# A change to a kernel

A Trainium2 kernel in raw Bass. Each change is traced through the code before it is run; then its result is given, and at the end why.

## The inputs

From the reference program:

~~~python
kernel_name = 'mk_xattn_ffn_d1_seqx_r8_371e19'
~~~

The reference program's inputs, by name, type and shape:

~~~text
x: float32 [32, 64, 128]
ctx_1024: float32 [32, 64, 128]
L0_xattn_Wq: float32 [128, 128]
L0_xattn_bq: float32 [128]
L0_xattn_Wk: float32 [128, 128]
L0_xattn_bk: float32 [128]
L0_xattn_Wv: float32 [128, 128]
L0_xattn_bv: float32 [128]
L0_ffn_gate_w: float32 [128, 8]
L0_ffn_gate_b: float32 [8]
L0_ffn_w1: float32 [8, 128, 1024]
L0_ffn_b1: float32 [8, 1024]
L0_ffn_w2: float32 [8, 512, 128]
L0_ffn_b2: float32 [8, 128]
~~~

## The kernel

This version passes the check below. Parts that the changes do not touch are left out, as marked.

~~~python
from contextlib import ExitStack
import numpy as np
import concourse.bass as bass
from concourse import mybir
F32 = mybir.dt.float32
F32R = mybir.dt.float32r
BF16 = mybir.dt.bfloat16
I32 = mybir.dt.int32
ALU = mybir.AluOpType
ACT = mybir.ActivationFunctionType
AX = mybir.AxisListType.X
P = 128
BATCH, SEQ, D = 32, 64, 128
TOK = BATCH * SEQ
NT = TOK // P
G = NT // 2
SLOTS = SEQ // 2
E = 8
FF = 512
FC = FF // P
CH = 2
XT = 256
MAX_TILES = (CH * TOK - E) // XT + E
HALVES = XT // P
AHEAD = 3
NCOL = HALVES * (MAX_TILES + AHEAD)
HOT_STARTS = (0, NT // 4, NT // 2, NT - NT // 4, NT - NT // 8)
HOT_PARTS = tuple(zip(HOT_STARTS, HOT_STARTS[1:] + (NT,)))
QUAD = D // 4
TURNS = (range(0, 4), range(4, 8), range(8, 12), range(12, 14), range(14, NT))
NEG = -3.0e38
LN_EPS = 1e-5
BACK = ((0, 3), (3, 8), (8, 13), (13, NT))
LOGISTIC_R, LOGISTIC_N = 3.9, 10
_W = [("ident", 128), ("fwd", 2 * 128), ("alt", 2 * 2), ("wave", 1), ("dc", 3 * 128),
      ("inv", 2 * 3 * 128), ("tri", 128), ("ones", 128), ("iota", 128), ("pcol", CH),
      ("rev", E), ("steps", E), ("reset", E * NT), ("dummy", NCOL)]
COL, _at = {}, 0
for _name, _n in _W:
    COL[_name] = (_at, _at + _n)
    _at += _n
NCONST = _at
NFIRST = COL["inv"][0]
FROM_RE = {(0, 0, 0): (0, 1), (0, 0, 1): (2, 1), (1, 0, 0): (2, -1), (1, 0, 1): (0, 1),
           (0, 1, 0): (1, 1), (0, 1, 1): (3, 1), (1, 1, 0): (3, 1), (1, 1, 1): (1, -1)}
FROM_IM = {(0, 0, 0): (1, -1), (0, 0, 1): (3, -1), (1, 0, 0): (3, -1), (1, 0, 1): (1, 1),
           (0, 1, 0): (0, 1), (0, 1, 1): (2, 1), (1, 1, 0): (2, -1), (1, 1, 1): (0, 1)}
def constants():
    sig = lambda v: 1.0 / (1.0 + np.exp(-v))
    decay, base = 0.1, 0.5
    dop, ser, nor = ((1 - decay) * base + decay * sig(v) for v in (0.7, 0.8, 0.6))
    mem_scale = 0.4 * dop + 0.3 * ser + 0.3 * nor
    c = np.zeros((P, NCONST), np.float64)
    def put(name, v):
        c[:, COL[name][0]:COL[name][1]] = np.asarray(v, np.float64).reshape(P, -1)
    s, k = np.arange(SEQ), np.arange(SLOTS)
# ... lines 57 to 81 left out
    put("wave", np.tile(1.0 + 0.1 * wave, 2))
# ... lines 83 to 85 left out
    put("iota", np.tile(np.arange(P), (P, 1)))
    put("pcol", np.arange(P)[:, None] + P * np.arange(CH)[None, :])
    put("rev", np.tile(E - np.arange(E), (P, 1)))
    put("steps", np.tile(XT * np.arange(E), (P, 1)))
    reset = np.ones((P, E, NT))
    reset[:, :, 0] = 0
    put("reset", reset)
# ... lines 93 to 102 left out
class Steps:
    def __init__(self, eng, sem):
        self.eng, self.sem, self.n, self.base = eng, sem, 0, 0
    def done(self, ins):
        ins.then_inc(self.sem, 1)
        self.n += 1
    def settle(self):
        self.eng.wait_ge(self.sem, self.base + self.n)
    def enter(self, at, per_body):
        self.start, self.per_body = self.n, per_body
        self.base, self.n = self.start + at * per_body, 0
    def leave(self, times):
        assert self.n == self.per_body, (self.n, self.per_body)
        self.base, self.n = 0, self.start + times * self.per_body
def build(nc, x, ctx_in, wq, bq, wk, bk, wv, bv, gate_w, gate_b, w1, b1, w2, b2, cst, nyq, out, mem_scale):
    xn_dram = nc.dram_tensor("xn_rows", [TOK, D], F32, kind="Internal").ap()
    y_rows = CH * TOK + P * NCOL
    y_dram = nc.dram_tensor("y_rows", [y_rows, D], F32, kind="Internal").ap()
    tiles = lambda ap: ap.rearrange("(t p) d -> p t d", p=P)
    x_t, ctx_t, out_t, xn_t = tiles(x), tiles(ctx_in), tiles(out), tiles(xn_dram)
    with ExitStack() as ctx:
        def sb(name, shape, dt=F32):
            return ctx.enter_context(nc.sbuf_tensor(name, shape, dt))
        def sem(name):
            return ctx.enter_context(nc.semaphore(name))
        const = sb("const", [P, NCONST])
# ... lines 129 to 148 left out
        w1_spare = sb("w1_spare", [P, 2, 2 * FF])
# ... lines 150 to 153 left out
        b2_sb = sb("b2_sb", [P, E, D])
# ... lines 155 to 157 left out
        spec = sb("spec", [P, 2, 2, 2, P])
# ... lines 159 to 176 left out
        chosen = sb("chosen", [P, E, NT])
        ranks = sb("ranks", [P, E, NT])
        slot_e = sb("slot_e", [P, E, NT])
        ex = sb("ex", [P, 10, E])
        ex2 = sb("ex2", [P, E, E])
        rowsum = sb("rowsum", [P, E], BF16)
        tri_b = sb("tri_b", [P, P], BF16)
        ones_b = sb("ones_b", [P, P], BF16)
        bounds = sb("bounds", [P, E], I32)
        slot = sb("slot", [P, CH * NT])
# ... lines 187 to 192 left out
        hot_val = shared_b[:].bitcast(BF16).rearrange("p (n a c) -> p n a c", a=2, c=NCOL)
        by_choice = lambda ap: ap.rearrange("p (j t) a c -> p j t a c", j=CH)
        row = sb("row", [P, 6, NCOL])
        lists_all = sb("lists_all", [P, MAX_TILES + 2 * AHEAD, 2, HALVES], I32)
        taken, taken_a = sb("taken", [1, 2]), sb("taken_a", [1, 1])
        lists_now = sb("lists_now", [P, 2, 2, HALVES], I32)
        xg, y_sb = spec[:, 0], spec[:, 1]
        xT_hi = sb("xT_hi", [P, XT], F32R)
        xT_lo = sb("xT_lo", [P, XT], F32R)
        act, silu = prod1, prod2
        x_now = sb("x_now", [P, HALVES, D])
# ... lines 204 to 206 left out
        bank = ctx.enter_context(nc.psum_tensor("bank", [P, 8, 512], F32))
        def C(name, rows=P):
            return const[0:rows, COL[name][0]:COL[name][1]]
        def sums_from(m2, s):
            n0 = m2[:, 0].rearrange("p q (c d) -> p q c d", d=QUAD)
            n1 = m2[:, 1].rearrange("p q (c d) -> p q c d", d=QUAD)
            add = s.rearrange("p (q r d) -> p q r d", q=2, d=QUAD)[:, :, 0:5:4]
            sub = s[:, 3 * QUAD:9 * QUAD].rearrange("p (q r d) -> p q r d", q=2, d=QUAD)[:, :, 0:3:2]
            return (add, n0[:, :, ::-1], n1), (sub, n0[:, ::-1, ::-1], n1[:, ::-1])
        const_in, rest_in, ctx_in_s, w_in, small_in = (sem(n) for n in ("const_in", "rest_in", "ctx_in", "w_in", "small_in"))
# ... lines 217 to 235 left out
        gap_ready, gap_exp, rowsum_ready, counted, bounds_ready, hot_hi_ready, hot_p_ready, hot_c_ready, hots_ready, listed, rows_ready = (
            sem(n) for n in ("gap_ready", "gap_exp", "rowsum_ready", "counted", "bounds_ready", "hot_hi_ready", "hot_p_ready", "hot_c_ready", "hots_ready",
                             "listed", "rows_ready"))
        gathered = [[sem(f"gathered{par}{h}") for h in range(HALVES)] for par in range(2)]
        scattered = [[sem(f"scattered{par}{h}") for h in range(HALVES)] for par in range(2)]
        x_moved, xT_turned, xT_hi_ready, xT_ready, up_done, silu_ready, act_ready, down_done, y_ready = (
            sem(n) for n in ("x_moved", "xT_turned", "xT_hi_ready", "xT_ready", "up_done", "silu_ready", "act_ready", "down_done", "y_ready"))
        lists_taken = sem("lists_taken")
# ... lines 244 to 247 left out
        def _(sp):
            for c in range(2):
                sp.dma_start(x_sb[:, 8 * c:8 * c + 8, :], x_t[:, 8 * c:8 * c + 8, :]).then_inc(x_in[c], 16)
            sp.dma_start(ctx_sb[:], ctx_t).then_inc(ctx_in_s, 16)
            sp.wait_ge(x_in[1], 16)
            sp.dma_start(w1_pair[0], w1[0:2].rearrange("e d h -> d e h")).then_inc(w1_in[0], 16)
            sp.dma_start(const[:, NFIRST:], cst[:, NFIRST:]).then_inc(rest_in, 16)
            sp.wait_ge(padded, 3)
            sp.dma_start(nyq_inv[0:BATCH, :], nyq).then_inc(nyq_in, 16)
            def load_w1(i):
                sp.dma_start(w1_pair[i], w1[2 * i:2 * i + 2].rearrange("e d h -> d e h")).then_inc(w1_in[i], 16)
            load_w1(1)
            sp.dma_start(b2_sb[:].rearrange("p e d -> p (e d)"),
                         b2.rearrange("e d -> (e d)").partition_broadcast(P)).then_inc(small_in, 16)
            sp.dma_start(w2_sb[:], w2.rearrange("e (c f) d -> f (e c) d", f=P)).then_inc(w2_in, 16)
            sp.wait_ge(x1_ready, G)
            load_w1(2)
            for c in range(4):
                sp.wait_ge(xn_ready, 4 * (c + 1))
                sp.dma_start(xn_t[:, 4 * c:4 * c + 4, :], q_sb[:, 4 * c:4 * c + 4, :]).then_inc(xn_out, 16)
            sp.wait_ge(xn_out, 64)
            load_w1(3)
            sp.wait_ge(bounds_ready, 1)
            last = sp.value_load(bounds[0:1, E - 1:E], min_val=E, max_val=MAX_TILES)
            for h in range(HALVES):
                sp.wait_ge(scattered[0][h], ((last + 1) // 2) * 16 + 16)
                sp.wait_ge(scattered[1][h], (last // 2) * 16 + 32)
            sp.wait_ge(w1_ready, E)
            y_back = y_dram[0:CH * TOK].rearrange("(p t j) d -> p t j d", t=NT, j=CH)
            for c, (first, end) in enumerate(BACK):
                sp.dma_start(y_in[:, first:end], y_back[:, first:end]).then_inc(y_in_s[c], 16)
            for c, (first, end) in enumerate(BACK):
                sp.wait_ge(res_ready, c + 1)
                sp.dma_start(out_t[:, first:end, :], res[:, first:end, :]).then_inc(out_done, 16)
            sp.wait_ge(out_done, 64)
        @block.scalar
        def _(a):
            a.dma_start(const[:, 0:NFIRST], cst[:, 0:NFIRST]).then_inc(const_in, 16)
            for i, w in enumerate((wq, wk, wv)):
                a.dma_start(w_raw[:, i, :], w).then_inc(w_in, 16)
            for i, b in enumerate((bq, bk, bv)):
                a.dma_start(bias_col[:, i:i + 1], b.unsqueeze(1)).then_inc(bias_in, 16)
            a.dma_start(b1_rows[:], b1.rearrange("e (c f) -> (e c) f", f=P)).then_inc(b1_in, 16)
            a.dma_start(gw_sb[:], gate_w).then_inc(small_in, 16)
            a.dma_start(gb_sb[:, 0, :], gate_b.partition_broadcast(P)).then_inc(small_in, 16)
            a.wait_ge(var_ready, 1)
            nc.scalar.activation(tok[:, 3, :], tok[:, 2, :], ACT.Sqrt).then_inc(sd_ready, 1)
            nc.scalar.activation(tok[:, 6, :], tok[:, 1, :], ACT.Sqrt, scale=float(D)).then_inc(sd_ready, 1)
            nc.scalar.activation(taken_a[:], tok[0:1, 2, 0:1], ACT.Exp)
            a.wait_ge(norm_ready, 1)
# ... lines 298 to 300 left out
            def to_basis(m, table):
                for (r, ri, c), (part, sign) in table.items():
                    at = r * 128 + ri * 64 + c * QUAD
                    nc.scalar.activation(basis[:, :, m, at:at + QUAD], turned[:, :, part * QUAD:(part + 1) * QUAD],
                                         ACT.Copy, scale=float(sign)).then_inc(basis_ready, 1)
            to_basis(0, FROM_RE)
            to_basis(1, FROM_IM)
            def high_part(e):
                if e % 2 == 0:
                    a.wait_ge(w1_in[e // 2], 16)
                nc.scalar.activation(w1_hi[:, e, :], w1_pair[e // 2][:, e % 2, :], ACT.Copy).then_inc(w1_hi_ready, 1)
            a.wait_ge(scale_ready, 1)
            def normalise(tiles):
                for t in tiles:
                    nc.scalar.activation(q_sb[:, t, :], x_sb[:, t, :], ACT.Identity,
                                         bias=tok[:, 10, t:t + 1], scale=tok[:, 9, t:t + 1]).then_inc(q_ready, 1)
            def keep_spectra(g, par):
                a.wait_ge(dft_done, g + 1)
                nc.scalar.activation(spec[:, par].rearrange("p s r n -> p (s r n)"), bank[:, par, :],
                                     ACT.Copy).then_inc(spec_ready, 1)
            def keep_q(g, par):
                a.wait_ge(qk_done, g + 1)
                nc.scalar.activation(q_basis[:, par, :], bank[:, 2 + par, 0:256], ACT.Copy).then_inc(q_basis_ready, 1)
# ... lines 324 to 345 left out
            def keep_x1T(n, tiles):
                a.wait_ge(x1_turned, n)
                k = len(tiles)
                nc.scalar.activation(x1T[:, tiles[0]:tiles[0] + k, :].rearrange("p t n -> p (t n)"),
                                     bank[:, x1T_bank(tiles[0]), 0:k * P], ACT.Copy).then_inc(x1T_ready, 1)
# ... lines 351 to 370 left out
            def keep_xT_hi(n):
                a.wait_ge(xT_turned, n + 1)
                nc.scalar.activation(xT_hi[:], bank[:, 4, 0:XT], ACT.Copy).then_inc(xT_hi_ready, 1)
# ... lines 374 to 391 left out
        def _(v):
            st = Steps(v, v_step)
            def op(fn, *args, **kw):
                if st.n:
                    st.settle()
                st.done(fn(*args, **kw))
            tt, ts, stt, cp = nc.vector.tensor_tensor, nc.vector.tensor_scalar, nc.vector.scalar_tensor_tensor, nc.vector.tensor_copy
            def ln_moments(part):
                me, mo, ve, vo = (stats[:, part, j] for j in (1, 4, 2, 5))
                st.done(tt(tok[:, 0, part], me, mo, ALU.add))
                st.done(tt(tok[:, 1, part], me, mo, ALU.subtract))
                st.done(tt(tok[:, 2, part], ve, vo, ALU.add))
                st.settle()
                st.done(ts(tok[:, 0, part], tok[:, 0, part], 0.5, None, ALU.mult))
                st.done(tt(tok[:, 1, part], tok[:, 1, part], tok[:, 1, part], ALU.mult))
                op(stt, tok[:, 1, part], tok[:, 1, part], D / 4.0, tok[:, 2, part], ALU.mult, ALU.add)
                st.settle()
                st.done(ts(tok[:, 2, part], tok[:, 1, part], 1.0 / D, LN_EPS, ALU.mult, ALU.add))
                return ts(tok[:, 1, part], tok[:, 1, part], 1.0 / D, None, ALU.mult)
            def ln_rstd(part):
                st.done(nc.vector.reciprocal(tok[:, 4, part], tok[:, 3, part]))
                op(tt, tok[:, 5, part], tok[:, 4, part], tok[:, 4, part], ALU.mult)
                op(tt, tok[:, 5, part], tok[:, 5, part], tok[:, 2, part], ALU.mult)
                op(ts, tok[:, 5, part], tok[:, 5, part], -0.5, 1.5, ALU.mult, ALU.add)
                op(tt, tok[:, 4, part], tok[:, 4, part], tok[:, 5, part], ALU.mult)
# ... lines 417 to 452 left out
            def low_part(e):
                if e < 2:
                    v.wait_ge(w1_first_hi, e + 1)
                else:
                    v.wait_ge(w1_hi_ready, e - 1)
                tt(w1_lo[:, e, :], w1_pair[e // 2][:, e % 2, :], w1_hi[:, e, :].bitcast(F32), ALU.subtract).then_inc(w1_ready, 1)
# ... lines 459 to 465 left out
            def multiply(left, right, prod, rows=P):
                n = prod.shape[1]
                for j in range(2):
                    l = left[:, :, j * QUAD:(j + 1) * QUAD].unsqueeze(2).to_broadcast([rows, n, 4, QUAD])
                    r = right[:, 128 * j:128 * j + 128].rearrange("p (m c) -> p m c", c=QUAD).unsqueeze(
                        1).to_broadcast([rows, n, 4, QUAD])
                    o = prod[:, :, 128 * j:128 * j + 128].rearrange("p n (m c) -> p n m c", c=QUAD)
                    last = tt(o, l, r, ALU.mult)
                return last
            def combine(half, dst):
                h = half[:].rearrange("p (i q) n -> p i q n", i=2)
                st.done(tt(dst[:, :, 0, :], h[:, :, 0, 0:64], h[:, :, 1, 64:128], ALU.subtract))
                st.done(tt(dst[:, :, 1, :], h[:, :, 0, 64:128], h[:, :, 1, 0:64], ALU.add))
            def residual(g, par):
                v.wait_ge(att_done, g + 1)
                pair = bass.ds(2 * g, 2)
                tt(x1_sb[:, pair, :], x_sb[:, pair, :], bank[:, 6 + par, 0:256].rearrange("p (t d) -> p t d", t=2),
                   ALU.add).then_inc(x1_ready, 1)
            def residual_stats(g):
                v.wait_ge(x1_ready, g + 1)
                for j in range(2):
                    st.done(nc.vector.bn_stats(stats[:, bass.ds(2 * g + j, 1), :], x1_sb[:, bass.ds(2 * g + j, 1), :]))
            def add_halves(prod, half):
                st.done(tt(half[:], prod[:, :, 0:128], prod[:, :, 128:256], ALU.add))
# ... lines 490 to 511 left out
            def combine_n(dst):
                st.done(tt(half_n[:], prod_n[:, :, 0:128], prod_n[:, :, 128:256], ALU.add))
                st.settle()
                tt(dst[:, 0, :], half_n[:, 0, 0:64], half_n[:, 1, 64:128], ALU.subtract).then_inc(nyq_sums, 1)
                tt(dst[:, 1, :], half_n[:, 0, 64:128], half_n[:, 1, 0:64], ALU.add).then_inc(nyq_sums, 1)
# ... lines 517 to 520 left out
            def nyquist_v():
                v.wait_ge(nyq_sums, 2)
                st.done(multiply(mat_n, bank[0:BATCH, 7, 128:384], prod_n, BATCH))
# ... lines 524 to 562 left out
            def choose(src, best, onehot):
                op(nc.vector.tensor_reduce, best, src, AX, ALU.max)
                op(tt, rt[:, 0], src, over_e(best), ALU.is_equal)
                op(tt, rt[:, 1], rt[:, 0], rev, ALU.mult)
                op(nc.vector.tensor_reduce, tok[:, 14, :], rt[:, 1], AX, ALU.max)
                op(tt, onehot, rev, over_e(tok[:, 14, :]), ALU.is_equal)
# ... lines 569 to 573 left out
            st.done(tt(chosen[:], by_e(hot[:, 0]), by_e(hot[:, 1]), ALU.add))
            tt(tok[:, 12, :], tok[:, 15, :], tok[:, 11, :], ALU.subtract).then_inc(gap_ready, 1)
            op(nc.vector.tensor_tensor_scan, ranks[:].rearrange("p e t -> p (e t)"), C("reset"),
               chosen[:].rearrange("p e t -> p (e t)"), 0.0, ALU.mult, ALU.add)
            st.settle()
            cp(rowsum[:], ranks[:, :, NT - 1]).then_inc(rowsum_ready, 1)
            v.wait_ge(counted, 1)
            op(cp, ex[:, 0, :], bank[:, 3, E:2 * E])
            op(tt, ex2[:], ex[:, 0, :].unsqueeze(2).to_broadcast([P, E, E]),
               C("steps").unsqueeze(1).to_broadcast([P, E, E]), ALU.is_gt)
            op(nc.vector.tensor_reduce, ex[:, 1, :], ex2[:], AX, ALU.add)
            op(ts, ex[:, 1, :], ex[:, 1, :], 1.0, None, ALU.max)
            op(nc.vector.tensor_tensor_scan, ex[:, 2, :], C("ones")[:, 0:E], ex[:, 1, :], 0.0, ALU.mult, ALU.add)
            op(tt, ex[:, 3, :], ex[:, 2, :], ex[:, 1, :], ALU.subtract)
            cp(bounds[:], ex[:, 2, :]).then_inc(bounds_ready, 1)
            op(stt, ex[:, 4, :], ex[:, 3, :], float(XT), bank[:, 3, 0:E], ALU.mult, ALU.add)
            op(tt, slot_e[:], ranks[:], chosen[:], ALU.subtract)
            op(tt, slot_e[:], slot_e[:], ex[:, 4, :].unsqueeze(2).to_broadcast([P, E, NT]), ALU.add)
            st.settle()
# ... lines 593 to 603 left out
            for j in range(CH):
                n = slice(j * NT, (j + 1) * NT)
                shape_hi = [P, NT, NCOL]
                tt(hot_hi[:, n], iota_b[:, 0:NCOL].unsqueeze(1).to_broadcast(shape_hi),
                   slot_f[:, 0, n].unsqueeze(2).to_broadcast(shape_hi), ALU.is_equal).then_inc(hot_hi_ready, 1)
            slot_lo = slot_f[:, 1, :].rearrange("p (j t) -> p j t", j=CH)
            for first, end in HOT_PARTS:
                shape_lo = [P, CH, end - first, P]
                tt(hot_lo.rearrange("p (j t) q -> p j t q", j=CH)[:, :, first:end],
                   iota_b[:].unsqueeze(1).unsqueeze(1).to_broadcast(shape_lo),
                   slot_lo[:, :, first:end].unsqueeze(3).to_broadcast(shape_lo), ALU.is_equal).then_inc(hots_ready, 1)
            by_tile = lambda ap: ap.rearrange("p (t h) -> p t h", h=HALVES)
            v.wait_ge(listed, 1)
            op(cp, row[:, 5, :], bank[:, 7, 0:NCOL])
            st.settle()
            st.done(stt(row[:, 0, :], bank[:, 7, NCOL:2 * NCOL], float(P), row[:, 5, :], ALU.mult, ALU.add))
            st.done(ts(row[:, 3, :], row[:, 5, :], float(P), float(-P), ALU.is_ge, ALU.mult))
            op(stt, row[:, 4, :], row[:, 0, :], float(-P), row[:, 3, :], ALU.add, ALU.add)
            st.done(stt(row[:, 1, :], bank[:, 7, NCOL:2 * NCOL], 0.0, C("dummy"), ALU.is_equal, ALU.mult))
            st.settle()
            ts(lists_all[:, 0:MAX_TILES + AHEAD, 0, :], by_tile(row[:, 4, :]), 0.0, None, ALU.max).then_inc(rows_ready, 1)
            op(ts, row[:, 5, :], row[:, 5, :], float(NT), -1.0, ALU.mult, ALU.add)
            op(tt, row[:, 5, :], row[:, 5, :], bank[:, 7, NCOL:2 * NCOL], ALU.add)
            op(stt, row[:, 2, :], row[:, 3, :], (CH * NT - 1.0 / P) / CH, row[:, 5, :], ALU.mult, ALU.add)
            st.settle()
            stt(lists_all[:, AHEAD:, 1, :], by_tile(row[:, 2, :]), float(CH), by_tile(row[:, 1, :]), ALU.mult, ALU.add).then_inc(rows_ready, 1)
            def keep_xT(n):
                v.wait_ge(xT_hi_ready, n + 1)
                tt(xT_lo[:], bank[:, 4, 0:XT], xT_hi[:].bitcast(F32), ALU.subtract).then_inc(xT_ready, 1)
            def move_x(n):
                cp(x_now[:], xg[:, bass.ds(n % 2, 1)].rearrange("p o h d -> p (o h) d")).then_inc(x_moved, 1)
            def end_of(e):
                return v.value_load(bounds[0:1, e:e + 1], min_val=e + 1, max_val=MAX_TILES)
            v.wait_ge(bounds_ready, 1)
            ends = [end_of(0), end_of(1)]
            v.wait_ge(w1_ready, 2)
            for e in range(2, 4):
                low_part(e)
            for h in range(HALVES):
                v.wait_ge(gathered[0][h], 16)
            move_x(0)
            keep_xT(0)
            for h in range(HALVES):
                v.wait_ge(gathered[1][h], 16)
            move_x(1)
            ends.append(end_of(2))
            for e in range(E):
                with v.Fori(ends[e - 1] if e else 0, ends[e]) as t:
                    v.wait_ge(down_done, t + 1)
                    for c in range(FC):
                        v.wait_ge(silu_ready, FC * t + c + 1)
                        stt(act[:, c, :], bank[:, c, 0:XT], b1_col[:, e * 2 * FC + c:e * 2 * FC + c + 1],
                            silu[:, c, :], ALU.add, ALU.mult).then_inc(act_ready, 1)
                    keep_xT(t + 1)
                    v.wait_ge(down_done, t + 2)
                    for h in range(HALVES):
                        v.wait_ge(scattered[0][h], (t // 2) * 16 + 16)
                        v.wait_ge(scattered[1][h], ((t + 1) // 2) * 16 + 16)
                    tt(y_sb[:, bass.ds(t % 2, 1)].rearrange("p o h d -> p (o h) d"), bank[:, 5:7, 0:D],
                       b2_sb[:, e:e + 1, :].to_broadcast([P, HALVES, D]), ALU.add).then_inc(y_ready, 1)
                    for h in range(HALVES):
                        v.wait_ge(gathered[0][h], (t // 2) * 16 + 32)
                        v.wait_ge(gathered[1][h], ((t + 1) // 2) * 16 + 16)
                    move_x(t + 2)
                if e < 4:
                    low_part(e + 4)
                if e + 3 < E:
                    ends.append(end_of(e + 3))
            v.wait_ge(gap_exp, 1)
            op(ts, tok[:, 5, :], tok[:, 13, :], 1.0, None, ALU.add)
            op(nc.vector.reciprocal, tok[:, 6, :], tok[:, 5, :])
# ... lines 675 to 677 left out
            for c, (first, end) in enumerate(BACK):
# ... lines 679 to 681 left out
                st.settle()
                v.wait_ge(second_ready, end)
                tt(res[:, first:end, :], res[:, first:end, :], y_in[:, first:end, 1, :], ALU.add).then_inc(res_ready, 1)
        @block.gpsimd
        def _(p):
# ... lines 687 to 689 left out
            copy = nc.gpsimd.tensor_copy
            def chain(fn, *args):
                if st.n:
                    st.settle()
                st.done(fn(*args))
# ... lines 695 to 697 left out
            st.settle()
            tt(bias_part[:, 6:9], bias_rest[:], bias_part[:, 3:6], ALU.subtract).then_inc(bias_split, 1)
            def finish(g, par):
                h = half2[:].rearrange("p (i q) n -> p i q n", i=2)
                p.wait_ge(prod2_ready, g + 1)
                tt(half2[:], prod2[:, :, 0:128], prod2[:, :, 128:256], ALU.add).then_inc(half2_ready, 1)
                p.wait_ge(half2_ready, g + 1)
                st.done(tt(mat2[:, :, 0, :], h[:, :, 0, 0:64], h[:, :, 1, 64:128], ALU.subtract))
                st.done(tt(mat2[:, :, 1, :], h[:, :, 0, 64:128], h[:, :, 1, 0:64], ALU.add))
                st.settle()
                if g >= 2:
                    p.wait_ge(att_done, g - 1)
                (o, n0, n1), (o2, m0, m1) = sums_from(mat2, sums[:, par])
                st.done(tt(o, n0, n1, ALU.add))
                tt(o2, m0, m1, ALU.subtract).then_inc(sums_ready, 1)
                st.settle()
            for g in range(G - 1):
                finish(g, g % 2)
            for n, (par, h) in enumerate((par, h) for par, h in ((0, 0), (0, 1), (1, 0), (1, 1), (1, 0), (1, 1))):
                at = CH * TOK + P * HALVES * MAX_TILES + 32 * n
                p.dma_start(y_dram[at:at + 32], const[0:32, 0:D]).then_inc(scattered[par][h], 16)
            p.wait_ge(bounds_ready, 1)
            last = p.value_load(bounds[0:1, E - 1:E], min_val=E, max_val=MAX_TILES)
            p.wait_ge(rows_ready, 1)
            def take_waits(cell):
                tt(taken[:, cell:cell + 1], C("pcol", 1)[:, 0:1], C("pcol", 1)[:, 0:1], ALU.add)
            def gather(par, offsets):
                for h in range(HALVES):
                    nc.gpsimd.indirect_dma_start(
                        out=xg[:, par, h, :], out_offset=None, in_=xn_dram,
                        in_offset=bass.IndirectOffsetOnAxis(ap=offsets[:, h:h + 1], axis=0)).then_inc(gathered[par][h], 16)
            def take_lists(t, par, pair):
                p.wait_ge(x_moved, t + 2)
                for h in range(HALVES):
                    p.wait_ge(scattered[par][h], 16 * pair + 16 * (1 + par))
                nc.gpsimd.tensor_copy(lists_now[:, par], lists_all[:, bass.ds(t + AHEAD, 1)].rearrange(
                    "p o k h -> p (o k) h")).then_inc(lists_taken, 1)
                p.wait_ge(lists_taken, t + 1)
            def scatter(t, par):
                p.wait_ge(y_ready, t + 2)
                take_waits(1)
                for h in range(HALVES):
                    nc.gpsimd.indirect_dma_start(
                        out=y_dram, out_offset=bass.IndirectOffsetOnAxis(ap=lists_now[:, par, 1, h:h + 1], axis=0),
                        in_=y_sb[:, par, h, :], in_offset=None).then_inc(scattered[par][h], 16)
            p.wait_ge(xn_out, 64)
            gather(0, lists_all[:, 0, 0])
            gather(1, lists_all[:, 1, 0])
            p.wait_ge(x_moved, 1)
            gather(0, lists_all[:, 2, 0])
            p.wait_ge(rows_ready, 2)
            with p.Fori(0, last // 2) as i:
                for par in range(2):
                    t = 2 * i + par
                    take_lists(t, par, i)
                    take_waits(0)
                    gather(1 - par, lists_now[:, par, 0])
                    scatter(t, par)
            with p.If(last % 2 == 1):
                take_lists(last - 1, 0, last // 2)
                scatter(last - 1, 0)
        @block.tensor
        def _(pe):
            pe.sem_inc(act_ready, FC)
# ... lines 762 to 765 left out
            def keep_warm(times):
                for _ in range(times):
                    mm(bank[:, 0, 0:256], warm[:, 0:P], warm[:], start=True, stop=True)
            pe.wait_ge(warm_ready, 1)
            keep_warm(64)
            pe.wait_ge(const_in, 16)
            pe.wait_ge(w_in, 48)
            for i in range(3):
                last = tr(bank[:, 6, i * D:(i + 1) * D], w_raw[:, i, :], ident)
            last.then_inc(w_turned, 1)
            def nyquist(s, src, tiles):
                for t in tiles:
                    if s == 0:
                        pe.wait_ge(q_ready, t + 1)
                    last = mm(bank[:, 7, s * BATCH + 2 * t:s * BATCH + 2 * t + 2], src[:, t, :],
                              C("alt")[:, 2 * s:2 * s + 2], start=True, stop=True, skip_group_check=True)
                return last
# ... lines 783 to 792 left out
            def dft(g):
                if g >= 2:
                    pe.wait_ge(spec_ready, g - 1)
                y = bank[:, g % 2, :].rearrange("p (s r n) -> p s r n", s=2, r=2)
                for s, src in ((1, ctx_sb), (0, q_sb)):
                    if s == 0:
                        pe.wait_ge(q_ready, 2 * g + 2)
                    for j in range(2):
                        last = mm(y[:, s, :, 64 * j:64 * j + 64], src[:, 2 * g + j, :],
                                  C("fwd")[:, 128 * s:128 * s + 128].rearrange("p (r n) -> p r n", r=2), start=True, stop=True)
                last.then_inc(dft_done, 1)
# ... lines 804 to 836 left out
            def turn_x1(groups):
                for tiles in groups:
                    for t in tiles:
                        pe.wait_ge(x1_ready, t // 2 + 1)
                        at = (t - tiles[0]) * P
                        last = tr(bank[:, x1T_bank(t), at:at + P], x1_sb[:, t, :], ident)
                    last.then_inc(x1_turned, 1)
            def gate_sum():
                pe.wait_ge(prod2_ready, G - 1)
                pe.wait_ge(small_in, 48)
                mm(bank[:, 4, NT * E:(NT + 1) * E], C("ones"), gw_sb[:], start=True, stop=True).then_inc(gate_done, 1)
            def gate(groups):
                for tiles in groups:
                    pe.wait_ge(x1T_ready, TURNS.index(tiles) + 1)
                    for t in tiles:
                        mm(bank[:, 4, t * E:(t + 1) * E], x1T[:, t, :], gw_sb[:], start=True, stop=True).then_inc(gate_done, 1)
# ... lines 853 to 910 left out
            def turn_x():
                for h in range(HALVES):
                    last = tr(bank[:, 4, h * P:(h + 1) * P], x_now[:, h, :], ident)
                last.then_inc(xT_turned, 1)
            def heat(times):
                for _ in range(times):
                    mm(bank[:, 0, 0:256], ident, C("fwd"), start=True, stop=True)
# ... lines 918 to 946 left out
_INS = ["x", "ctx_1024", "L0_xattn_Wq", "L0_xattn_bq", "L0_xattn_Wk", "L0_xattn_bk", "L0_xattn_Wv", "L0_xattn_bv",
        "L0_ffn_gate_w", "L0_ffn_gate_b", "L0_ffn_w1", "L0_ffn_b1", "L0_ffn_w2", "L0_ffn_b2"]
def kernel(**inputs):
# ... lines 950 to 953 left out
    for name in _INS:
# ... lines 955 to 958 left out
        args.append(nc.dram_tensor(f"in_{name}", arr.shape, mybir.dt.from_np(arr.dtype), kind="ExternalInput").ap())
    cst, nyq, mem_scale = constants()
    for name, arr in (("const_table", cst), ("const_nyquist", nyq)):
        arrays[name] = arr
        args.append(nc.dram_tensor(name, arr.shape, F32, kind="ExternalInput").ap())
    out = nc.dram_tensor("out_0", (TOK, D), F32, kind="ExternalOutput").ap()
# ... lines 965 to 968 left out
~~~

## The check

Each version is built for the chip and then run in the instruction-level simulator with its race detector on. The run must end, and the outputs must be finite and agree with the reference within bounds. A version can fail by a data race, a semaphore race, a deadlock, NaN or inf, wrong values, a read of memory that it has not written, or a refusal by the build. The simulator fills memory that was never written with NaN and refuses most reads of bytes that still belong to an earlier tile.

## Change 1, to the kernel above

~~~diff
--- before.py
+++ after.py
@@ -22,8 +22,12 @@
 XT = 256
 MAX_TILES = (CH * TOK - E) // XT + E
 HALVES = XT // P
-AHEAD = 3
-NCOL = HALVES * (MAX_TILES + AHEAD)
+MIN_BLOCKS, MAX_BLOCKS = CH * TOK // P, (CH * TOK - E) // P + E
+XSLOTS, YSLOTS = 8, 4
+AHEAD = XSLOTS + 1
+NCOL = MAX_BLOCKS + 10
+PARTS = TOK // P
+X_BASE, Y_BASE = 64, 80
 HOT_STARTS = (0, NT // 4, NT // 2, NT - NT // 4, NT - NT // 8)
 HOT_PARTS = tuple(zip(HOT_STARTS, HOT_STARTS[1:] + (NT,)))
 QUAD = D // 4
@@ -34,7 +38,7 @@
 LOGISTIC_R, LOGISTIC_N = 3.9, 10
 _W = [("ident", 128), ("fwd", 2 * 128), ("alt", 2 * 2), ("wave", 1), ("dc", 3 * 128),
       ("inv", 2 * 3 * 128), ("tri", 128), ("ones", 128), ("iota", 128), ("pcol", CH),
-      ("rev", E), ("steps", E), ("reset", E * NT), ("dummy", NCOL)]
+      ("rev", E), ("steps", PARTS), ("reset", E * NT), ("dummy", NCOL), ("place", 7 * (E + 1))]
 COL, _at = {}, 0
 for _name, _n in _W:
     COL[_name] = (_at, _at + _n)
@@ -86,7 +90,13 @@
     put("iota", np.tile(np.arange(P), (P, 1)))
     put("pcol", np.arange(P)[:, None] + P * np.arange(CH)[None, :])
     put("rev", np.tile(E - np.arange(E), (P, 1)))
-    put("steps", np.tile(XT * np.arange(E), (P, 1)))
+    put("steps", np.tile(P * np.arange(PARTS), (P, 1)))
+    place = np.zeros((7, E + 1))
+    place[0], place[1], place[2], place[3] = 65, 512, 32, 256
+    place[4] = [64] * (E - 1) + [0, 2]
+    place[5] = [1] * (E + 1)
+    place[6] = [64 ** (e % 3) for e in range(E + 1)]
+    put("place", np.tile(place.reshape(-1), (P, 1)))
     reset = np.ones((P, E, NT))
     reset[:, :, 0] = 0
     put("reset", reset)
@@ -116,7 +126,7 @@
         self.base, self.n = 0, self.start + times * self.per_body
 def build(nc, x, ctx_in, wq, bq, wk, bk, wv, bv, gate_w, gate_b, w1, b1, w2, b2, cst, nyq, out, mem_scale):
     xn_dram = nc.dram_tensor("xn_rows", [TOK, D], F32, kind="Internal").ap()
-    y_rows = CH * TOK + P * NCOL
+    y_rows = CH * TOK + P * NCOL + X_BASE + Y_BASE
     y_dram = nc.dram_tensor("y_rows", [y_rows, D], F32, kind="Internal").ap()
     tiles = lambda ap: ap.rearrange("(t p) d -> p t d", p=P)
     x_t, ctx_t, out_t, xn_t = tiles(x), tiles(ctx_in), tiles(out), tiles(xn_dram)
@@ -177,8 +187,10 @@
         chosen = sb("chosen", [P, E, NT])
         ranks = sb("ranks", [P, E, NT])
         slot_e = sb("slot_e", [P, E, NT])
-        ex = sb("ex", [P, 10, E])
-        ex2 = sb("ex2", [P, E, E])
+        ex = sb("ex", [P, 8, E])
+        ex2 = sb("ex2", [P, E, PARTS])
+        place = sb("place", [1, 6, E + 1])
+        where = sb("where", [1, E + 4], I32)
         rowsum = sb("rowsum", [P, E], BF16)
         tri_b = sb("tri_b", [P, P], BF16)
         ones_b = sb("ones_b", [P, P], BF16)
@@ -193,10 +205,11 @@
         hot_val = shared_b[:].bitcast(BF16).rearrange("p (n a c) -> p n a c", a=2, c=NCOL)
         by_choice = lambda ap: ap.rearrange("p (j t) a c -> p j t a c", j=CH)
         row = sb("row", [P, 6, NCOL])
-        lists_all = sb("lists_all", [P, MAX_TILES + 2 * AHEAD, 2, HALVES], I32)
-        taken, taken_a = sb("taken", [1, 2]), sb("taken_a", [1, 1])
-        lists_now = sb("lists_now", [P, 2, 2, HALVES], I32)
-        xg, y_sb = spec[:, 0], spec[:, 1]
+        lists_all = sb("lists_all", [P, NCOL + AHEAD, 2], I32)
+        taken_a = sb("taken_a", [1, 1])
+        lists_now = sb("lists_now", [P, 4, 2, 2], I32)
+        xg = spec[:].rearrange("p a s r n -> p (a s r) n")
+        y_sb = w1_spare[:, 0, 0:YSLOTS * D].rearrange("p (k d) -> p k d", d=D)
         xT_hi = sb("xT_hi", [P, XT], F32R)
         xT_lo = sb("xT_lo", [P, XT], F32R)
         act, silu = prod1, prod2
@@ -236,8 +249,9 @@
         gap_ready, gap_exp, rowsum_ready, counted, bounds_ready, hot_hi_ready, hot_p_ready, hot_c_ready, hots_ready, listed, rows_ready = (
             sem(n) for n in ("gap_ready", "gap_exp", "rowsum_ready", "counted", "bounds_ready", "hot_hi_ready", "hot_p_ready", "hot_c_ready", "hots_ready",
                              "listed", "rows_ready"))
-        gathered = [[sem(f"gathered{par}{h}") for h in range(HALVES)] for par in range(2)]
-        scattered = [[sem(f"scattered{par}{h}") for h in range(HALVES)] for par in range(2)]
+        gathered = [sem(f"gathered{r}") for r in range(2)]
+        scattered = [sem(f"scattered{r}") for r in range(2)]
+        where_ready, passed = sem("where_ready"), sem("passed")
         x_moved, xT_turned, xT_hi_ready, xT_ready, up_done, silu_ready, act_ready, down_done, y_ready = (
             sem(n) for n in ("x_moved", "xT_turned", "xT_hi_ready", "xT_ready", "up_done", "silu_ready", "act_ready", "down_done", "y_ready"))
         lists_taken = sem("lists_taken")
@@ -267,11 +281,10 @@
                 sp.dma_start(xn_t[:, 4 * c:4 * c + 4, :], q_sb[:, 4 * c:4 * c + 4, :]).then_inc(xn_out, 16)
             sp.wait_ge(xn_out, 64)
             load_w1(3)
-            sp.wait_ge(bounds_ready, 1)
-            last = sp.value_load(bounds[0:1, E - 1:E], min_val=E, max_val=MAX_TILES)
-            for h in range(HALVES):
-                sp.wait_ge(scattered[0][h], ((last + 1) // 2) * 16 + 16)
-                sp.wait_ge(scattered[1][h], (last // 2) * 16 + 32)
+            sp.wait_ge(where_ready, 1)
+            count = sp.value_load(where[0:1, E + 3:E + 4], min_val=MIN_BLOCKS + 2, max_val=MAX_BLOCKS + 2)
+            for r in range(2):
+                sp.wait_ge(scattered[r], ((count + (3 - r)) // 2) * 16 + (Y_BASE - 32))
             sp.wait_ge(w1_ready, E)
             y_back = y_dram[0:CH * TOK].rearrange("(p t j) d -> p t j d", t=NT, j=CH)
             for c, (first, end) in enumerate(BACK):
@@ -578,15 +591,19 @@
             st.settle()
             cp(rowsum[:], ranks[:, :, NT - 1]).then_inc(rowsum_ready, 1)
             v.wait_ge(counted, 1)
-            op(cp, ex[:, 0, :], bank[:, 3, E:2 * E])
-            op(tt, ex2[:], ex[:, 0, :].unsqueeze(2).to_broadcast([P, E, E]),
-               C("steps").unsqueeze(1).to_broadcast([P, E, E]), ALU.is_gt)
-            op(nc.vector.tensor_reduce, ex[:, 1, :], ex2[:], AX, ALU.add)
-            op(ts, ex[:, 1, :], ex[:, 1, :], 1.0, None, ALU.max)
-            op(nc.vector.tensor_tensor_scan, ex[:, 2, :], C("ones")[:, 0:E], ex[:, 1, :], 0.0, ALU.mult, ALU.add)
-            op(tt, ex[:, 3, :], ex[:, 2, :], ex[:, 1, :], ALU.subtract)
+            op(tt, ex2[:], bank[:, 3, E:2 * E].unsqueeze(2).to_broadcast([P, E, PARTS]),
+               C("steps").unsqueeze(1).to_broadcast([P, E, PARTS]), ALU.is_gt)
+            st.settle()
+            st.done(nc.vector.tensor_reduce(ex[:, 0, :], ex2[:, :, 0::2], AX, ALU.add))
+            st.done(nc.vector.tensor_reduce(ex[:, 1, :], ex2[:], AX, ALU.add))
+            op(ts, ex[:, 0:2, :], ex[:, 0:2, :], 1.0, None, ALU.max)
+            st.settle()
+            for i in range(2):
+                st.done(nc.vector.tensor_tensor_scan(ex[:, 2 + i, :], C("ones")[:, 0:E], ex[:, i, :], 0.0, ALU.mult, ALU.add))
+            st.settle()
             cp(bounds[:], ex[:, 2, :]).then_inc(bounds_ready, 1)
-            op(stt, ex[:, 4, :], ex[:, 3, :], float(XT), bank[:, 3, 0:E], ALU.mult, ALU.add)
+            st.done(tt(ex[:, 4, :], ex[:, 3, :], ex[:, 1, :], ALU.subtract))
+            op(stt, ex[:, 4, :], ex[:, 4, :], float(P), bank[:, 3, 0:E], ALU.mult, ALU.add)
             op(tt, slot_e[:], ranks[:], chosen[:], ALU.subtract)
             op(tt, slot_e[:], slot_e[:], ex[:, 4, :].unsqueeze(2).to_broadcast([P, E, NT]), ALU.add)
             st.settle()
@@ -612,7 +629,6 @@
                 tt(hot_lo.rearrange("p (j t) q -> p j t q", j=CH)[:, :, first:end],
                    iota_b[:].unsqueeze(1).unsqueeze(1).to_broadcast(shape_lo),
                    slot_lo[:, :, first:end].unsqueeze(3).to_broadcast(shape_lo), ALU.is_equal).then_inc(hots_ready, 1)
-            by_tile = lambda ap: ap.rearrange("p (t h) -> p t h", h=HALVES)
             v.wait_ge(listed, 1)
             op(cp, row[:, 5, :], bank[:, 7, 0:NCOL])
             st.settle()
@@ -621,34 +637,40 @@
             op(stt, row[:, 4, :], row[:, 0, :], float(-P), row[:, 3, :], ALU.add, ALU.add)
             st.done(stt(row[:, 1, :], bank[:, 7, NCOL:2 * NCOL], 0.0, C("dummy"), ALU.is_equal, ALU.mult))
             st.settle()
-            ts(lists_all[:, 0:MAX_TILES + AHEAD, 0, :], by_tile(row[:, 4, :]), 0.0, None, ALU.max).then_inc(rows_ready, 1)
+            ts(lists_all[:, 0:NCOL, 0], row[:, 4, :], 0.0, None, ALU.max).then_inc(rows_ready, 1)
             op(ts, row[:, 5, :], row[:, 5, :], float(NT), -1.0, ALU.mult, ALU.add)
             op(tt, row[:, 5, :], row[:, 5, :], bank[:, 7, NCOL:2 * NCOL], ALU.add)
             op(stt, row[:, 2, :], row[:, 3, :], (CH * NT - 1.0 / P) / CH, row[:, 5, :], ALU.mult, ALU.add)
             st.settle()
-            stt(lists_all[:, AHEAD:, 1, :], by_tile(row[:, 2, :]), float(CH), by_tile(row[:, 1, :]), ALU.mult, ALU.add).then_inc(rows_ready, 1)
+            stt(lists_all[:, AHEAD:, 1], row[:, 2, :], float(CH), row[:, 1, :], ALU.mult, ALU.add).then_inc(rows_ready, 1)
             def keep_xT(n):
                 v.wait_ge(xT_hi_ready, n + 1)
                 tt(xT_lo[:], bank[:, 4, 0:XT], xT_hi[:].bitcast(F32), ALU.subtract).then_inc(xT_ready, 1)
-            def move_x(n):
-                cp(x_now[:], xg[:, bass.ds(n % 2, 1)].rearrange("p o h d -> p (o h) d")).then_inc(x_moved, 1)
-            def end_of(e):
-                return v.value_load(bounds[0:1, e:e + 1], min_val=e + 1, max_val=MAX_TILES)
-            v.wait_ge(bounds_ready, 1)
-            ends = [end_of(0), end_of(1)]
+            def move_x(slots):
+                for h in range(HALVES):
+                    last = cp(x_now[:, h:h + 1, :], xg[:, bass.ds(slots[h], 1), :])
+                last.then_inc(x_moved, 1)
+            def place_of(e):
+                w = v.value_load(where[0:1, e:e + 1], min_val=0, max_val=64 ** 3 - 1)
+                return w % 32, (w // 32) % 16, w // 512
+            v.wait_ge(where_ready, 1)
+            places = [place_of(0), place_of(1)]
             v.wait_ge(w1_ready, 2)
             for e in range(2, 4):
                 low_part(e)
-            for h in range(HALVES):
-                v.wait_ge(gathered[0][h], 16)
-            move_x(0)
+            for r in range(2):
+                v.wait_ge(gathered[r], X_BASE + 16)
+            move_x([0, 1])
             keep_xT(0)
-            for h in range(HALVES):
-                v.wait_ge(gathered[1][h], 16)
-            move_x(1)
-            ends.append(end_of(2))
+            places.append(place_of(2))
             for e in range(E):
-                with v.Fori(ends[e - 1] if e else 0, ends[e]) as t:
+                end, back, odd = places[e]
+                with v.Fori(places[e - 1][0] if e else 0, end) as t:
+                    first = 2 * t + back
+                    for r in range(2):
+                        v.wait_ge(gathered[r], ((first + (5 - r)) // 2) * 16)
+                    ahead = first + 2 + ((t + odd) // 64) * (XSLOTS - 1)
+                    move_x([ahead % XSLOTS, (ahead + 1) % XSLOTS])
                     v.wait_ge(down_done, t + 1)
                     for c in range(FC):
                         v.wait_ge(silu_ready, FC * t + c + 1)
@@ -656,19 +678,17 @@
                             silu[:, c, :], ALU.add, ALU.mult).then_inc(act_ready, 1)
                     keep_xT(t + 1)
                     v.wait_ge(down_done, t + 2)
+                    for r in range(2):
+                        v.wait_ge(scattered[r], ((first + (1 - r)) // 2) * 16)
                     for h in range(HALVES):
-                        v.wait_ge(scattered[0][h], (t // 2) * 16 + 16)
-                        v.wait_ge(scattered[1][h], ((t + 1) // 2) * 16 + 16)
-                    tt(y_sb[:, bass.ds(t % 2, 1)].rearrange("p o h d -> p (o h) d"), bank[:, 5:7, 0:D],
-                       b2_sb[:, e:e + 1, :].to_broadcast([P, HALVES, D]), ALU.add).then_inc(y_ready, 1)
-                    for h in range(HALVES):
-                        v.wait_ge(gathered[0][h], (t // 2) * 16 + 32)
-                        v.wait_ge(gathered[1][h], ((t + 1) // 2) * 16 + 16)
-                    move_x(t + 2)
+                        y = tt(y_sb[:, bass.ds((first + h) % YSLOTS, 1), :], bank[:, 5 + h:6 + h, 0:D],
+                               b2_sb[:, e:e + 1, :], ALU.add)
+                    y.then_inc(y_ready, 1)
                 if e < 4:
                     low_part(e + 4)
                 if e + 3 < E:
-                    ends.append(end_of(e + 3))
+                    places.append(place_of(e + 3))
+            v.sem_inc(y_ready, 4)
             v.wait_ge(gap_exp, 1)
             op(ts, tok[:, 5, :], tok[:, 13, :], 1.0, None, ALU.add)
             op(nc.vector.reciprocal, tok[:, 6, :], tok[:, 5, :])
@@ -711,51 +731,97 @@
                 st.done(tt(o, n0, n1, ALU.add))
                 tt(o2, m0, m1, ALU.subtract).then_inc(sums_ready, 1)
                 st.settle()
+            p.wait_ge(const_in, 16)
+            at = CH * TOK + P * NCOL + CH
+            for s, base in zip(gathered + scattered, (X_BASE, X_BASE, Y_BASE, Y_BASE)):
+                for _ in range(base // 16):
+                    p.dma_start(y_dram[at:at + 1], const[0:1, 0:D]).then_inc(s, 16)
+                    at += 1
             for g in range(G - 1):
                 finish(g, g % 2)
-            for n, (par, h) in enumerate((par, h) for par, h in ((0, 0), (0, 1), (1, 0), (1, 1), (1, 0), (1, 1))):
-                at = CH * TOK + P * HALVES * MAX_TILES + 32 * n
-                p.dma_start(y_dram[at:at + 32], const[0:32, 0:D]).then_inc(scattered[par][h], 16)
+            table = C("place", 1).rearrange("p (k e) -> p k e", e=E + 1)
+            pl = lambda i, n=E: place[:, i, 0:n]
             p.wait_ge(bounds_ready, 1)
-            last = p.value_load(bounds[0:1, E - 1:E], min_val=E, max_val=MAX_TILES)
+            tiles_end, blocks_end = ex[0:1, 2, :], ex[0:1, 3, :]
+            chain(tt, pl(0), tiles_end, tiles_end, ALU.add)
+            chain(tt, pl(0), pl(0), blocks_end, ALU.subtract)
+            st.done(tt(pl(1, 1), tiles_end[:, 0:1], tiles_end[:, 0:1], ALU.subtract))
+            chain(copy, place[:, 1, 1:E], pl(0, E - 1))
+            chain(tt, pl(2), pl(0), pl(1), ALU.subtract)
+            st.done(tt(pl(3), table[:, 0, 0:E], tiles_end, ALU.subtract))
+            chain(tt, pl(1), pl(1), table[:, 2, 0:E], ALU.mult)
+            chain(tt, pl(3), pl(3), pl(2), ALU.mult)
+            st.done(tt(pl(1), table[:, 3, 0:E], pl(1), ALU.subtract))
+            chain(tt, pl(3), pl(3), table[:, 1, 0:E], ALU.mult)
+            chain(tt, pl(3), pl(3), pl(1), ALU.add)
+            chain(tt, pl(3), pl(3), tiles_end, ALU.add)
+            chain(copy, where[:, 0:E], pl(3))
+            st.done(tt(pl(4), table[:, 4, 0:E], blocks_end, ALU.subtract))
+            chain(tt, pl(5, 1), tiles_end[:, 0:1], tiles_end[:, 0:1], ALU.subtract)
+            chain(copy, place[:, 5, E - 1:E], pl(5, 1))
+            chain(copy, place[:, 5, E:E + 1], pl(5, 1))
+            chain(tt, pl(5, E - 1), pl(4, E - 1), pl(2, E - 1), ALU.mult)
+            chain(tt, pl(5, E + 1), pl(5, E + 1), table[:, 6, :], ALU.mult)
+            three = place[:, 5, :].rearrange("p (a b) -> p b a", b=3)
+            chain(tt, place[:, 4, 0:3], three[:, 0], three[:, 1], ALU.add)
+            chain(tt, place[:, 4, 0:3], place[:, 4, 0:3], three[:, 2], ALU.add)
+            chain(tt, place[:, 4, 3:4], blocks_end[:, E - 1:E], table[:, 4, E:E + 1], ALU.add)
+            st.settle()
+            copy(where[:, E:E + 4], place[:, 4, 0:4]).then_inc(where_ready, 1)
+            p.wait_ge(where_ready, 1)
+            words = [p.value_load(where[0:1, E + a:E + a + 1], min_val=0, max_val=64 ** 3 - 1) for a in range(3)]
+            odd = [(words[n // 3] // 64 ** (n % 3)) % 64 for n in range(E - 1)]
+            groups = (p.value_load(where[0:1, E + 3:E + 4], min_val=MIN_BLOCKS + 2, max_val=MAX_BLOCKS + 2)) // XSLOTS
             p.wait_ge(rows_ready, 1)
-            def take_waits(cell):
-                tt(taken[:, cell:cell + 1], C("pcol", 1)[:, 0:1], C("pcol", 1)[:, 0:1], ALU.add)
-            def gather(par, offsets):
-                for h in range(HALVES):
-                    nc.gpsimd.indirect_dma_start(
-                        out=xg[:, par, h, :], out_offset=None, in_=xn_dram,
-                        in_offset=bass.IndirectOffsetOnAxis(ap=offsets[:, h:h + 1], axis=0)).then_inc(gathered[par][h], 16)
-            def take_lists(t, par, pair):
-                p.wait_ge(x_moved, t + 2)
-                for h in range(HALVES):
-                    p.wait_ge(scattered[par][h], 16 * pair + 16 * (1 + par))
-                nc.gpsimd.tensor_copy(lists_now[:, par], lists_all[:, bass.ds(t + AHEAD, 1)].rearrange(
-                    "p o k h -> p (o k) h")).then_inc(lists_taken, 1)
-                p.wait_ge(lists_taken, t + 1)
-            def scatter(t, par):
-                p.wait_ge(y_ready, t + 2)
-                take_waits(1)
-                for h in range(HALVES):
-                    nc.gpsimd.indirect_dma_start(
-                        out=y_dram, out_offset=bass.IndirectOffsetOnAxis(ap=lists_now[:, par, 1, h:h + 1], axis=0),
-                        in_=y_sb[:, par, h, :], in_offset=None).then_inc(scattered[par][h], 16)
+            def gather(offsets, into, r):
+                nc.gpsimd.indirect_dma_start(
+                    out=into, out_offset=None, in_=xn_dram,
+                    in_offset=bass.IndirectOffsetOnAxis(ap=offsets, axis=0)).then_inc(gathered[r], 16)
+            def scatter(k, pair, r):
+                n = k
+                for z in odd:
+                    n = n + (k + z) // 64
+                p.wait_ge(y_ready, n // 2 + 2)
+                p.wait_ge(scattered[r], (k // 2) * 16 + Y_BASE)
+                p.sem_inc(passed, 1)
+                nc.gpsimd.indirect_dma_start(
+                    out=y_dram, out_offset=bass.IndirectOffsetOnAxis(ap=lists_now[:, pair, r, 1:2], axis=0),
+                    in_=y_sb[:, (2 * pair + r) % YSLOTS, :], in_offset=None).then_inc(scattered[r], 16)
+            def take_lists(k, pair, kinds, n, at):
+                nc.gpsimd.tensor_copy(lists_now[:, pair, 0:n, kinds], lists_all[:, bass.ds(k + AHEAD, n), kinds]).then_inc(lists_taken, 1)
+                p.wait_ge(lists_taken, at)
             p.wait_ge(xn_out, 64)
-            gather(0, lists_all[:, 0, 0])
-            gather(1, lists_all[:, 1, 0])
+            for j in range(XSLOTS):
+                if j >= 2:
+                    p.wait_ge(gathered[j % 2], X_BASE + 16 * (j // 2))
+                gather(lists_all[:, j, 0:1], xg[:, j, :], j % 2)
             p.wait_ge(x_moved, 1)
-            gather(0, lists_all[:, 2, 0])
+            p.wait_ge(gathered[0], X_BASE + 16 * (XSLOTS // 2))
+            gather(lists_all[:, XSLOTS, 0:1], xg[:, 0, :], 0)
             p.wait_ge(rows_ready, 2)
-            with p.Fori(0, last // 2) as i:
-                for par in range(2):
-                    t = 2 * i + par
-                    take_lists(t, par, i)
-                    take_waits(0)
-                    gather(1 - par, lists_now[:, par, 0])
-                    scatter(t, par)
-            with p.If(last % 2 == 1):
-                take_lists(last - 1, 0, last // 2)
-                scatter(last - 1, 0)
+            with p.Fori(0, groups) as i:
+                for pair in range(XSLOTS // 2):
+                    k = XSLOTS * i + 2 * pair
+                    p.wait_ge(gathered[1], (4 * i + (pair + 1)) * 16 + X_BASE)
+                    p.wait_ge(gathered[0], (4 * i + (pair + 2)) * 16 + X_BASE)
+                    for r in range(2):
+                        p.wait_ge(scattered[r], (4 * i + pair) * 16 + (Y_BASE - 48))
+                    take_lists(k, pair, slice(0, 2), 2, 4 * i + (pair + 1))
+                    for r in range(2):
+                        slot = (2 * pair + r + 1) % XSLOTS
+                        scatter(k + r, pair, r)
+                        p.wait_ge(gathered[1 - r], ((k + (r + AHEAD)) // 2) * 16 + X_BASE)
+                        p.sem_inc(passed, 1)
+                        gather(lists_now[:, pair, r, 0:1], xg[:, slot, :], 1 - r)
+            for pair, n in ((0, 2), (1, 2), (2, 1)):
+                k = XSLOTS * groups + 2 * pair
+                for r in range(2):
+                    p.wait_ge(scattered[r], (k // 2) * 16 + (Y_BASE - 48))
+                p.wait_ge(gathered[1], (k // 2 + 1) * 16 + X_BASE)
+                p.wait_ge(gathered[0], (k // 2 + 2) * 16 + X_BASE)
+                take_lists(k, pair, slice(1, 2), n, 4 * groups + (pair + 1))
+                for r in range(n):
+                    scatter(k + r, pair, r)
         @block.tensor
         def _(pe):
             pe.sem_inc(act_ready, FC)
~~~

### Trace

1. Hunks in order.
 - Constants: `AHEAD` 3 to 9, `NCOL` 52 to 49 (MAX_BLOCKS 31+8 = 39, plus 10), `PARTS` 16, bases 64 and 80.
 - Table: `steps` widened to 16, `place` of 63 columns added.
 - `y_rows` grows by 144.
 - `ex`, `ex2` reshaped; `place`, `where` new.
 - `lists_all`, `lists_now` reshaped; `xg` is now all of `spec`; `y_sb` moves to `w1_spare`.
 - Semaphores: `gathered[r]`, `scattered[r]`, `where_ready`, `passed`.
 - SP: final scatter wait.
 - Vector: block counts, row lists, `move_x`, `place_of`, expert loop, `v.sem_inc(y_ready, 4)`.
 - GpSimd: base DMAs, packed words, gather/scatter by block of 128 rows.

2. Counts. `ex2` compares the count with 0, 128, ..., 1920; an expert holds at most 2048 rows, so 16 steps suffice. The `0::2` reduction gives 256-row tiles, the full one gives blocks. Both scans are settled before `cp(bounds[:], ...)` increments `bounds_ready`, so GpSimd may read rows 2 and 3 of `ex`. Neither row is rewritten in printed lines. The compare has one PSUM input, which is legal.

3. Packing on GpSimd. `pl(0)` = 2·tiles − blocks = odd experts so far; `pl(1)` = those before e; `pl(2)` = whether e is odd. The result is `where[e]` = tiles_end + 32·(8 − skipped) + 512·odd·(65 − tiles_end). Decoding: tiles_end ≤ 23 < 32, 1 ≤ back ≤ 8 < 16, third field ≤ 64. The maximum is below 33,100, exact in fp32. Each read of a preceding result is behind a `chain` settle; the two `st.done` writes without one do not read an unsettled value. The second set gives three words of 64-ary digits `odd·(64 − blocks_end)`; places 7 and 8 of row 5 are zeroed before the multiply. `three[:, b]` picks b, 3+b, 6+b, matching `words[n // 3] // 64 ** (n % 3)`. `place` columns lie behind `rest_in`; Vector's own use of `steps` and `rev` from that load precedes `bounds_ready`. Its printed wait is among the omitted lines.

4. Vector indices. With b the block number, `first` = b + 8. For the last tile of an odd expert, t + odd = 64, so `ahead` = first + 9, slot b+1; otherwise slot b+2. An odd expert's unused half is therefore reread as the next expert's first block, as needed.

5. Does Vector read X slots before they arrive? The wait is `((first + (5 - r)) // 2) * 16`. Less 64, r=0 gives (b+5)//2 even blocks and r=1 gives (b+4)//2 odd ones: exactly all blocks up to b+3. At b=0 that is 2 and 2, blocks 0 to 3. Closed by those counts.

6. Is an X slot overwritten too early? After scatter of block k+r, the gather puts block k+r+9 in slot (k+r+1)%8. The scatter waits `n // 2 + 2`, where n adds the odd experts ended by k, so its tile's y is written (the offset of one is an initial increment in omitted lines, used by the former `t + 2` as well). That iteration began by moving the next tile, which includes block k+r+1. The early gather of block 8 into slot 0 follows `x_moved` 1. `x_now` itself is rewritten only after the previous `keep_xT`, hence after the transpose and the high part. No early overwrite.

7. Y slots. Wait `((first + (1 - r)) // 2) * 16`, less 80: (b−1)//2 even and (b−2)//2 odd scatters, exactly all blocks up to b−3, those being replaced in four slots. `w1_spare` has the size of a weight pair; the list of pairs is omitted. Pair 2 is loaded after `x1_ready` and pair 3 after `xn_out`, consistent with reused token buffers; the spare would then be pair 0 or 1. Their low parts run on Vector before the loop, each after its high part. This stays partly unseen.

8. One DMA per semaphore? The Trainium skill's DMA page warns that two in-flight DMAs sharing a semaphore can meet an intermediate count. Scatter k first waits `(k // 2) * 16 + Y_BASE`, all earlier scatters of its parity. Gather of block k+r+9 waits `((k + (r + AHEAD)) // 2) * 16 + X_BASE`: for block 9, four earlier odd gathers. So one gather and one scatter per parity are in flight. The base DMAs do overlap, and Vector's first wait is for 64 out of 80. It protects no data: fresh y slots have no earlier scatter. Every wait that protects data needs the full base. A strict detector might still object.

9. `lists_now[:, pair]` reuse. At k=8i+2·pair, the waits demand gathers through k+1 and k+2, and 4i+pair−3 scatters of each parity: precisely the previous users of that pair. `lists_taken` then orders the copy before the DMA. Trip i=0, pair 3 requires five even gathers; block 8 was issued before the loop.

10. Ends. For nb=39, count=41, groups=5: loop scatters 0–39, tail 40–44. Gathers reach block 48, the last of 49 columns. `lists_all` kind 1 reaches index 53 < 58, written from 9. For nb=38, groups=5 as well, scatters through 44 = nb+6. The extra waits need at most T+5 on `y_ready`; 1+T+4 supplies it. For nb=37, count 39, groups=4: tail covers 32–36, just through nb−1. Vector asks for at most block nb+2; gathers reach 8·groups+8 ≥ nb+3. No deadlock.

11. SP. Less 80, the wait is (nb+1−r)//2, all real blocks by parity. Dummy scatters still running go to rows past 4096; the `dummy` formula is omitted. Base rows start at 4096+6272+2 and number 18, inside the extra 144.

12. `v.sem_inc(y_ready, 4)`: can it overtake the last y? The PSUM page says a sequencer-only instruction does not wait for prior engine work to complete. If `sem_inc` is such an instruction, the last block's scatter could pass while the final `tt` is in flight. Vector has just waited on nothing after that `tt`; the loop's end intervenes. GpSimd must also clear earlier waits before that scatter, which does not order it. How the builder emits `sem_inc` is not settled here, so this stays an open hazard, not a certain fault.

13. Space and legality. The additions are about 700 bytes per partition, partly offset by narrower `NCOL` buffers. `y_sb`, PSUM and bias operands all have shape [P, 1, D]. An odd `NCOL` leaves bf16 pairs of 98 elements, still element aligned. The size of `shared_b` is omitted.

14. Weighing: all index, slot and semaphore counts agree exactly at first, middle and last trips. The riskiest access is the final scatter behind `v.sem_inc(y_ready, 4)`, a possible race; next, `y_sb` in `w1_spare`, where low parts before the loop appear to close it. Slot reuse is closed by `p.wait_ge(y_ready, n // 2 + 2)`. A pass is the likelier forecast, with a race over the trailing increment as the main alternative.

Verdict before the run: it passes the check (chance of passing: 66 in 100).

### Result

The version failed with a semaphore race.

~~~text
SemaphoreRace: Pool (I-4834) waits for semaphore $188 y_ready >= 22, which can be met by DVE (I-2040) (incremented it to 22) and also by DVE (I-2053) (incremented it to 26): on hardware the wait may pass after either.
~~~

## Trying a fix

Step 12 found this: DVE I-2053 is `v.sem_inc(y_ready, 4)`, 22 to 26, unordered after I-2040, the last tile's `tt` at 22, which Pool I-4834 needs. Vector must first wait for tiles plus one; no other printed bulk increment follows counted engine work.

~~~diff
--- before.py
+++ after.py
@@ -689,4 +689,5 @@
                 if e + 3 < E:
                     places.append(place_of(e + 3))
+            v.wait_ge(y_ready, places[E - 1][0] + 1)
             v.sem_inc(y_ready, 4)
             v.wait_ge(gap_exp, 1)
~~~

The last `places` entry holds the tile total, 21 here, so Vector waits for 22, and the increment to 26 is ordered after every counted one. Its own `tt` supplies that count, so no deadlock is added. A left risk is a race the first report hid: the dummy scatters beside `y_back`. The old base DMAs overlapped like the new ones and passed. Chance of passing: 77 in 100.

The patched version passed the check.

The run confirms the placement: with Vector held for the tile total plus one, the semaphore race is gone and none shows behind it; no chip ran it. It cures the fault and keeps the change. The wait gives up only letting Vector's sequencer pass the last `tt` unfinished. The `+ 1`, and so "21 here", rest on an increment in left-out lines, which the original `t + 2` wait supports. No other printed place needs mending.

## Why change 1 failed

The Trainium skill's PSUM page gives the rule: semaphore ops run on the sequencer, which waits only for earlier instructions to be dispatched, so a bare increment does not mark their completion. Before the change only one-step increments attached to each tile's `tt` followed the initial one, so a scatter's `t + 2` could not be met early. By that page a chip could scatter stale rows too (not run).

The trace in hindsight. Step 12 reached the place and stated the hazard, then left it open with "How the builder emits `sem_inc` is not settled here". The PSUM page that it cites lists semaphore ops among sequencer-only instructions, and the printed call attaches the increment to no compute instruction. The threshold of the last real scatter, one above the tile count, is within reach of the bare increment.

Step 10 checked only that the sum, 1 + T + 4, supplies T + 5. That total is right but says nothing about which increment meets the wait for T + 1. Step 14 then ranked a pass above a race already traced. Step 6 concluded from the wait for `n // 2 + 2` that the tile's y is written, and step 14 called slot reuse closed by the same wait. For the last tile the first does not hold, because the bare increment can meet that wait before the `tt` has completed.

Step 8's doubt about overlapping base DMAs and Vector's wait for 64 applies to the patched version too, which keeps those lines and passed.

Three smaller slips did not bear on the result. Step 1 says that `y_rows` grows by 144, but `NCOL` falls from 52 to 49, so it shrinks from 10752 to 10512; the 18 base rows from 10370 still fit. Step 3 speaks of two `st.done` writes without a settle, but the hunk prints four in that stretch; none of them reads an unsettled value. Step 6 puts block k+r+1 always in the next tile; when block k+r is the first half of a full tile, block k+r+1 is the second half of that same tile and was moved one iteration earlier.

To carry over. When a change adds a bare `sem_inc` to a semaphore that compute instructions also raise, look at each wait whose threshold the bare increment could help to meet before the increments that the wait counts have all landed. The bare increment must be ordered after those increments, as the added wait does here, or after the wait itself. Reaching the final total is not enough.
